# A change to a kernel

A Trainium2 kernel in raw Bass. Each change is traced through the code before it is run; then its result is given, and at the end why.

## The inputs

From the reference program:

~~~python
kernel_name = 'mk_xattn_seq_d2_seqx_r8_ae75f2'
~~~

The reference program's inputs, by name, type and shape:

~~~text
x: float32 [4, 256, 256]
ctx_2048: float32 [4, 256, 256]
mask_1x1xSxS2_fc1: float32 [1, 1, 256, 256]
mask_Bx1xSxS2_ff1: float32 [4, 1, 256, 256]
L0_xattn_ln1_s: float32 [256]
L0_xattn_ln1_b: float32 [256]
L0_xattn_w_qkv: float32 [256, 768]
L0_xattn_b_qkv: float32 [768]
L0_xattn_w_ao: float32 [256, 256]
L0_xattn_b_ao: float32 [256]
L0_xattn_ln2_s: float32 [256]
L0_xattn_ln2_b: float32 [256]
L0_xattn_w_q: float32 [256, 256]
L0_xattn_b_q: float32 [256]
L0_xattn_w_kv: float32 [256, 512]
L0_xattn_b_kv: float32 [512]
L0_xattn_w_co: float32 [256, 256]
L0_xattn_b_co: float32 [256]
L0_xattn_ln3_s: float32 [256]
L0_xattn_ln3_b: float32 [256]
L0_xattn_w1: float32 [256, 1024]
L0_xattn_b1: float32 [1024]
L0_xattn_w2: float32 [1024, 256]
L0_xattn_b2: float32 [256]
L1_xattn_ln1_scale: float32 [256]
L1_xattn_ln1_offset: float32 [256]
L1_xattn_wq1: float32 [256, 2048]
L1_xattn_bq1: float32 [2048]
L1_xattn_wk1: float32 [256, 2048]
L1_xattn_bk1: float32 [2048]
L1_xattn_wv1: float32 [256, 2048]
L1_xattn_bv1: float32 [2048]
L1_xattn_wo1: float32 [2048, 256]
L1_xattn_bo1: float32 [256]
L1_xattn_bias_k1: float32 [1, 1, 16, 128]
L1_xattn_bias_v1: float32 [1, 1, 16, 128]
L1_xattn_ln2_scale: float32 [256]
L1_xattn_ln2_offset: float32 [256]
L1_xattn_wq2: float32 [256, 2048]
L1_xattn_bq2: float32 [2048]
L1_xattn_wk2: float32 [256, 2048]
L1_xattn_bk2: float32 [2048]
L1_xattn_wv2: float32 [256, 2048]
L1_xattn_bv2: float32 [2048]
L1_xattn_wo2: float32 [2048, 256]
L1_xattn_bo2: float32 [256]
L1_xattn_bias_k2: float32 [1, 1, 16, 128]
L1_xattn_bias_v2: float32 [1, 1, 16, 128]
L1_xattn_ln_mlp_scale: float32 [256]
L1_xattn_ln_mlp_offset: float32 [256]
L1_xattn_w_fc1: float32 [256, 1024]
L1_xattn_b_fc1: float32 [1024]
L1_xattn_w_fc2: float32 [1024, 256]
L1_xattn_b_fc2: float32 [256]
~~~

## The kernel

This version passes the check below. Parts that the changes do not touch are left out, as marked.

~~~python
from contextlib import ExitStack
import concourse.bass as bass
import concourse.mybir as mybir
P = 128
B, S, D = 4, 256, 256
TOK = B * S
NT = TOK // P
KD = D // P
QT = S // P
H0, HD0 = 16, 16
H1, HD1 = 16, 128
FF = 1024
# ... lines 13 to 21 left out
SP = S + 2
# ... lines 23 to 32 left out
def build(nc, x_in, enc_in, mask_self, mask_cross, consts, vec_in, row_in, w_qkv_in, w_ao_in, w_q_in, w_kv_in,
          w_co_in, w1_in, w2_in, wf1_in, wf2_in, wqk_in, wv_in, wo_in, vb_in, out):
# ... lines 35 to 39 left out
    with ExitStack() as ctx:
        def sb(name, shape, dt=f32):
            return in_turn.enter_context(nc.sbuf_tensor(name, shape, dt))
        def sem(name):
            return ctx.enter_context(nc.semaphore(name))
        in_turn = ctx
        x_acc = sb("x_acc", [P, NT, D])
        encT = sb("encT", [P, KD, TOK], f32)
# ... lines 48 to 50 left out
        ident = const[:, 0:P]
        head_rows = [const[:, P + j:P + j + 1] for j in range(HG)]
        vec = sb("vec", [P, NVEC])
        row = sb("row", [1, len(ROWS), D])
        ones = sb("ones", [1, P])
        neg_half = sb("neg_half", [P, NT])
        zeros = sb("zeros", [P, 1])
        stats = sb("stats", [P, NT, 6])
        mean_var = sb("mean_var", [P, NT, 2])
        var_eps = sb("var_eps", [P, NT])
        rstd = sb("rstd", [P, NT])
        xn = sb("xn", [P, NT, D])
# ... lines 63 to 68 stand in the diff
        raw_vb = sb("raw_vb", [P, 2, 2 * HD1])
        bkh = sb("bkh", [P, PH * H1], f32r)
        bkl = sb("bkl", [P, PH * H1], f32r)
        in_turn = ExitStack()
        gelu_h = sb("gelu_h", [P, NF, CH], f32r)
        in_turn.close()
        in_turn = ctx
        ch = sb("ch", [P, 2, TOK], f32r)
        cl = sb("cl", [P, 2, TOK], f32r)
        first = ExitStack()
        in_turn = first
        w_qkv = sb("w_qkv", [P, KD, 3 * D])
        w_ao = sb("w_ao", [P, KD, D])
        w_q = sb("w_q", [P, KD, D])
        w_kv = sb("w_kv", [P, KD, 2 * D])
        w_co = sb("w_co", [P, KD, D])
# ... lines 85 to 91 left out
        msk_next, msk, pen = sb("msk_next", [P, QT, S]), sb("msk", [P, QT, S]), sb("pen", [P, QT, S])
# ... lines 93 to 107 left out
        w_down_h, w_down_l = sb("w_down_h", [P, NF, D], f32r), sb("w_down_l", [P, NF, D], f32r)
# ... lines 109 to 116 left out
        vh = sb("vh", [P, NT, 2 * HD1], f32r)
        vl = sb("vl", [P, NT, 2 * HD1], f32r)
        pr = [sb(f"pr{i}", [P, QT, S + 1]) for i in range(4)]
        wqk_h = [sb(f"wqk_h{i}", [P, 2, KD, HD1], f32r) for i in range(2)]
        wqk_l = [sb(f"wqk_l{i}", [P, 2, KD, HD1], f32r) for i in range(2)]
        wv_h = sb("wv_h", [P, KD, 2 * HD1], f32r)
        wv_l = sb("wv_l", [P, KD, 2 * HD1], f32r)
        wo_h = sb("wo_h", [P, 2, D], f32r)
        wo_l = sb("wo_l", [P, 2, D], f32r)
        v_bias = sb("v_bias", [P, 2 * HD1])
        vt = [sb(f"vt{i}", [P, 2, 2 * HD1]) for i in range(2)]
        mx = sb("mx", [P, 4, QT])
        nm = sb("nm", [P, 4, QT])
        sums = sb("sums", [P, 4, QT])
        rs = sb("rs", [P, 4, QT])
        pn = [sb(f"pn{i}", [P, QT, S]) for i in range(2)]
# ... lines 133 to 138 stand in the diff
        d_qk = [sem("d_qk0"), sem("d_qk1")]
        d_v, d_o, d_vb, d_out = sem("d_v"), sem("d_o"), sem("d_vb"), sem("d_out")
        init = sem("init")
        enc_mm, enc_ev = sem("enc_mm"), sem("enc_ev")
        enc_hi, enc_lo = sem("enc_hi"), sem("enc_lo")
        ln_st, ln_mv, ln_eps, ln_rstd, ln_xn = (sem(n) for n in ("ln_st", "ln_mv", "ln_eps", "ln_rstd", "ln_xn"))
        ln_mm, ln_ev = sem("ln_mm"), sem("ln_ev")
        h_hi, h_lo = sem("h_hi"), sem("h_lo")
        a_encb, a_mask = sem("a_encb"), sem("a_mask")
        a_qmm, a_qev, a_kmm, a_kev, a_vmm, a_vev = (sem(n) for n in ("a_qmm", "a_qev", "a_kmm", "a_kev", "a_vmm", "a_vev"))
        a_kp, a_s, a_t, a_u, a_p, a_rs, a_pn, a_tmm, a_tev, a_pv, a_cev = (sem(n) for n in (
            "a_kp", "a_s", "a_t", "a_u", "a_p", "a_rs", "a_pn", "a_tmm", "a_tev", "a_pv", "a_cev"))
        a_qhi, a_khi = sem("a_qhi"), sem("a_khi")
        a_zero = sem("a_zero")
        a_omm, a_x = sem("a_omm"), sem("a_x")
        m_up, m_gelu, m_ghi, m_glo, m_down, m_x = (sem(n) for n in ("m_up", "m_gelu", "m_ghi", "m_glo", "m_down", "m_x"))
        m_whi, m_wlo = sem("m_whi"), sem("m_wlo")
        w_qk, w_v, w_o, w_vb, kb = (sem(n) for n in ("w_qk", "w_v", "w_o", "w_vb", "kb"))
        g_mm, g_hi, g_lo = sem("g_mm"), sem("g_hi"), sem("g_lo")
        v_mm, v_t, v_hi, v_lo = sem("v_mm"), sem("v_t"), sem("v_hi"), sem("v_lo")
        s_mm, s_max, s_nm, s_exp, s_rs, s_pn = (sem(n) for n in ("s_mm", "s_max", "s_nm", "s_exp", "s_rs", "s_pn"))
        t_mm, t_hi, t_lo = sem("t_mm"), sem("t_hi"), sem("t_lo")
        pv_mm, c_hi, c_lo = sem("pv_mm"), sem("c_hi"), sem("c_lo")
        o_mm, o_x = sem("o_mm"), sem("o_x")
# ... lines 163 to 168 left out
        HALF = NT // 2
        def ln_l0(a, b):
            return (a, 2 * a, QT, 2 * b, 0)
        def ln_half(k, half):
            return (2 * B + 2 * k + half, 4 * B + NT * k + HALF * half, HALF, HALF * half, HALF * half)
        def before(a, kind, b):
            return (0, B - 1) if isinstance(a, int) and a == B else (kind, b - 1)
# ... lines 176 to 179 left out
        def held(eng, reg, value):
            if isinstance(value, int):
# ... lines 182 to 191 left out
                with eng.Fori(1, B - 1) as b:
                    attention(b + B, 1, b, False, (1, b + 1))
                attention(2 * B - 1, 1, B - 1, False, None)
            return loop
        def weight_part(i):
            if i < NF // 2:
                at = slice(i * 2 * P, (i + 1) * 2 * P)
                return tuple(w[:, :, at] for w in (w_up, w_up_h, w_up_l))
            at = slice(2 * i - NF, 2 * i - NF + 2)
            return tuple(w[:, at, :] for w in (w_down, w_down_h, w_down_l))
        block = ctx.enter_context(nc.Block())
# ... lines 203 to 213 stand in the diff
                for i in range(2):
                    if not first:
                        sp.wait_ge(w_qk, n * 4 + 2 * i - 2)
                    sp.dma_start(raw_qk[i][:, :, :, :], wqk_in[ds(n * 2 + i, 1)].rearrange(
                        "a p (c k m) -> p (a c) k m", c=2, k=KD)).then_inc(d_qk[i], 16)
                    if i == 0:
                        if not first:
                            sp.wait_ge(w_v, n * 2)
                        sp.dma_start(raw_v[:, :, :], wv_in[ds(n, 1)].rearrange(
                            "a p (k m) -> p (a k) m", k=KD)).then_inc(d_v, 16)
                        if not first:
                            sp.wait_ge(w_vb, n)
                        sp.dma_start(raw_vb[:, :, :], vb_in[ds(n, 1)].rearrange(
                            "a (c m) -> a c m", c=2).to_broadcast([P, 2, 2 * HD1])).then_inc(d_vb, 16)
                if not first:
                    sp.wait_ge(w_o, n * 2)
                sp.dma_start(raw_o[:, :, :], wo_in[ds(n, 1)].rearrange(
                    "a p (c m) -> p (a c) m", c=2)).then_inc(d_o, 16)
            load_pair(0, True)
            sp.wait_ge(a_mask, 2)
            sp.dma_start(msk_next[:, :, :], mask_cross[0:S, :].rearrange("(t p) k -> p t k", p=P)).then_inc(d_m, 16)
            with sp.Fori(1, B) as b:
                count = held(sp, count_reg, b * 2 + 2)
                sp.wait_ge(d_x, 16)
                sp.wait_ge(a_mask, count)
                sp.dma_start(msk_next[:, :, :], mask_cross[ds(b * S, S), :].rearrange(
                    "(t p) k -> p t k", p=P)).then_inc(d_m, 16)
            sp.wait_ge(m_wlo, NF)
            sp.dma_start(w_up[:, :, :], wf1_in.rearrange("(k p) n -> p k n", p=P)).then_inc(d_up2, 16)
            sp.dma_start(w_down[:, :, :], wf2_in.rearrange("(k p) n -> p k n", p=P)).then_inc(d_up2, 16)
            with sp.Fori(1, PH * PAIRS) as n:
                load_pair(n, False)
            for j in range(NT // 2):
                sp.wait_ge(m_x, NT // 2 + j + 1)
                sp.dma_start(out[2 * j * P:(2 * j + 2) * P, :].rearrange("(t p) d -> p t d", p=P),
                             x_acc[:, 2 * j:2 * j + 2, :]).then_inc(d_out, 16)
            sp.wait_ge(d_out, 16 * (NT // 2))
        @block.gpsimd
        def _(pool):
# ... lines 253 to 263 left out
            pool.tensor_scalar(bkh[:, :], vec[:, VEC["bias_k"]:VEC["bias_k"] + PH * H1], 1.0, 1.0,
                               ALU.mult, ALU.mult).then_inc(init, 1)
            pool.wait_ge(init, 4)
            pool.tensor_tensor(bkl[:, :], vec[:, VEC["bias_k"]:VEC["bias_k"] + PH * H1], bkh[:, :],
                               ALU.subtract).then_inc(init, 1)
            def layer_norm(call):
                c, t0, n, _, at = call
                count = held(pool, count_reg, t0 + n)
                pool.wait_ge(init, 3)
                pool.wait_ge(ln_mv, count)
                pool.tensor_scalar(var_eps[:, at:at + n], mean_var[:, at:at + n, 1], 1.0, EPS, ALU.mult,
# ... lines 275 to 281 stand in the diff
                    count = held(pool, count_reg, unit + 1)
                else:
                    count = None
                if isinstance(g, int) and g < 4:
                    used = None
                else:
                    used = held(pool, other_reg, g - 3)
                pool.wait_ge(init, 3)
                if count is not None:
                    pool.wait_ge(a_kev, count)
                if used is not None:
                    pool.wait_ge(a_s, used)
                for dst, src in ((kph, kxh), (kpl, kxl)):
                    pool.tensor_scalar(dst[h % 4][:, :], src[:, h // HG, :], head_rows[h % HG],
                                       -float(HD0) ** -0.5, ALU.mult, ALU.mult).then_inc(a_kp, 1)
            def normalise(g, h):
                count = held(pool, count_reg, g + 1)
                turned = None if isinstance(g, int) and g < 4 else held(pool, other_reg, g - 3)
# ... lines 300 to 306 left out
            def attention0(a, kind, b, first, next):
                g = a * H0
                if first:
                    layer_norm(ln_l0(0, 0))
                    key_rows(0, 0, 0)
                    key_rows(1, 1, 0)
                for s in range(H0):
                    if s + 2 < H0:
                        key_rows(g + s + 2, s + 2, a * 2 + (s + 2) // HG)
                    elif next is not None:
                        key_rows(g + s + 2, s + 2 - H0, a * 2 + 2)
                    if s >= 1:
                        normalise(g + s - 1, s - 1)
                    elif not first:
                        normalise(g - 1, H0 - 1)
# ... lines 322 to 327 stand in the diff
                        layer_norm(ln_half(0, 0))
                if next is None:
                    normalise(g + H0 - 1, H0 - 1)
            all_l0(attention0)(pool)
            def mlp_weights_lo(m, parts):
                for i in parts:
                    raw, hi, lo = weight_part(i)
                    pool.wait_ge(m_whi, NF * m + i + 1)
                    pool.tensor_tensor(lo, raw, hi, ALU.subtract).then_inc(m_wlo, 1)
            mlp_weights_lo(0, range(NF // 2))
            layer_norm(ln_half(0, 1))
            mlp_weights_lo(0, range(NF // 2, NF))
            pool.wait_ge(enc_hi, 1)
            pool.tensor_tensor(encTl[:, :, :], encT[:, :, :], encTh[:, :, :], ALU.subtract).then_inc(enc_lo, 1)
            layer_norm(ln_half(1, 0))
# ... lines 343 to 357 left out
            def key_bias(n, c, scores_done):
# ... lines 359 to 361 left out
                for dst, src in ((kh, bkh), (kl, bkl)):
                    pool.tensor_copy(dst[:, :, 2 * c:2 * c + 2, S:SP], src[:, ds(n * 2, 2)].unsqueeze(
# ... lines 364 to 377 left out
            def pair(n, first, last):
                for s in range(STEPS):
                    g = n * STEPS + s
                    if s >= 1 or not first:
                        norm(g - 1, (s - 1) % STEPS)
                    if s == 0:
                        key_bias(n, 1, g)
                    if s == 1 and not first:
                        value_lo(n, 1)
                    if s == 3:
                        value_lo(n, 2)
                    if not last:
                        if s == 2:
                            qk_lo(n + 1, 0)
                        if s == 4:
                            v_bias_(n + 1)
                            v_lo_(n + 1)
                    if s == 5:
                        o_lo_(n)
                        if not last:
                            key_bias(n + 1, 0, n * STEPS + 4)
                    if s == 6:
                        if not last:
                            qk_lo(n + 1, 1)
                        value_lo(n, 3)
                    if s == 7 and not last:
                        value_lo(n + 1, 0)
                if last:
                    norm(n * STEPS + STEPS - 1, STEPS - 1)
            with pool.Fori(0, PH) as ph:
                n0 = ph * PAIRS
# ... lines 409 to 411 left out
                layer_norm(ln_half(ph + 1, 1))
# ... lines 413 to 416 left out
                pair(n0, True, False)
                with pool.Fori(1, PAIRS - 1) as p:
                    pair(n0 + p, False, False)
                pair(n0 + (PAIRS - 1), False, True)
                layer_norm(ln_half(ph + 2, 0))
            mlp_weights_lo(1, range(NF // 2))
            layer_norm(ln_half(PH + 1, 1))
            mlp_weights_lo(1, range(NF // 2, NF))
        @block.scalar
        def _(act):
# ... lines 427 to 429 left out
            act.activation(v0[:, :, :, HD0:HD0 + P], zeros[:, 0:1].unsqueeze(2).unsqueeze(3).to_broadcast(
                [P, QT, H0, P]), ACT.Copy).then_inc(a_zero, 1)
            act.wait_ge(d_vec, 16)
            def ln_out(call, dst, banks, scale, offset):
                _, t0, n, _, at = call
                for j in range(n // 2):
# ... lines 436 to 442 left out
                    if dst is hT:
                        act.wait_ge(ln_ev, t0 + 2 * j + 2)
                        tokens = slice((at + 2 * j) * P, (at + 2 * j + 2) * P)
                        act.activation(hTh[:, :, tokens], hT[:, :, tokens], ACT.Copy).then_inc(h_hi, 1)
# ... lines 447 to 456 left out
            def vals(unit):
                u, m = unit
                act.wait_ge(a_vmm, u + 1)
                for t in range(QT):
                    act.activation(v0[:, t, m * HG:(m + 1) * HG, 0:HD0], bank[7 - m][:, t * P:(t + 1) * P].rearrange(
                        "p (h d) -> p h d", h=HG), ACT.Copy).then_inc(a_vev, 1)
# ... lines 463 to 467 left out
            def attention0(a, kind, b, first, next):
# ... lines 469 to 472 left out
                def pt(g, h):
                    act.wait_ge(a_tmm, g + 1)
                    if not (isinstance(g, int) and g < 2):
                        act.wait_ge(a_pv, g - 1)
                    act.activation(pt0[h % 2][:, :, :], bank[2 + h % 2][:, :], ACT.Copy).then_inc(a_tev, 1)
                if first:
                    normed(0, 0)
                    queries((0, 0), 0)
                    keys((0, 0), 0)
                    vals((0, 0))
                for s in range(H0):
                    if s >= TURN_LAG or not first:
                        pt(g + s - TURN_LAG, (s - TURN_LAG) % H0)
                    act.wait_ge(a_u, (g + s) * 2 + 2)
                    if not (isinstance(g, int) and g + s < 2):
                        act.wait_ge(a_pn, (g + s) * 2 - 2)
# ... lines 489 to 494 stand in the diff
                        keys((a * 2 + 1, 1), kind)
                    if s == 4:
                        vals((a * 2 + 1, 1))
                        if not first:
                            context((a * 2 - 1, 1), before(a, kind, b)[0])
                    if s == 7 and next is not None:
                        normed(a + 1, next[0])
                    if s == 9 and next is not None:
                        queries((a * 2 + 2, 0), next[0])
                    if s == 10 and next is not None:
                        keys((a * 2 + 2, 0), next[0])
                    if s == 12:
                        context((a * 2, 0), kind)
                        if next is not None:
                            vals((a * 2 + 2, 0))
                if next is None:
# ... lines 511 to 521 stand in the diff
                    if i == NF // 2:
                        ln_out(ln_half(call, 0), hT, (6, 7), scale, offset)
                    raw, hi, _ = weight_part(i)
                    act.activation(hi, raw, ACT.Copy).then_inc(m_whi, 1)
                for c in range(TOK // CH):
                    if c == 1:
                        ln_out(ln_half(call, c), hT, (6, 7), scale, offset)
                    for f in range(NF):
                        n = (2 * m + c) * NF + f
                        act.wait_ge(m_up, n + 1)
                        if n >= 2:
                            act.wait_ge(m_glo, n - 1)
# ... lines 534 to 536 left out
                        act.activation(gelu_h[:, f, :], gelu[f % 2][:, :], ACT.Copy).then_inc(m_ghi, 1)
# ... lines 538 to 555 left out
            def split_hi(hi, raw, loaded, count, s):
                act.wait_ge(loaded, count)
                act.activation(hi, raw, ACT.Copy).then_inc(s, 1)
# ... lines 559 to 567 left out
            def value_hi(n, j):
                act.wait_ge(v_t, PAST + n * 4 + j + 1)
                act.activation(vh[:, 2 * j:2 * j + 2, :], vt[j % 2][:, :, :], ACT.Copy).then_inc(v_hi, 1)
            def pt_hi(g, s):
                act.wait_ge(t_mm, PAST + g + 1)
                act.activation(pth[s % 2][:, :, :], bank[4][:, :], ACT.Copy).then_inc(t_hi, 1)
            def ctx_hi(g, s, n):
                hh, b = s % 2, s // 2
                count = held(act, count_reg, PAST + g + 1)
                act.wait_ge(d_vec, 16)
                act.wait_ge(pv_mm, count)
                act.activation(ch[:, hh, b * S:(b + 1) * S], bank[5][:, 0:S], ACT.Identity,
                               bias=col("bias_v", n * 2 + hh), scale=1.0).then_inc(c_hi, 1)
            def exps(g, s):
                act.wait_ge(s_nm, g + 1)
                for t in range(QT):
                    act.activation(pr[s % 4][:, t, :], bank[2 * (s % 2) + t][:, 0:S + 1], ACT.Exp,
                                   bias=nm[:, s % 4, t:t + 1], scale=float(HD1) ** -0.5,
                                   accum_out=sums[:, s % 4, t:t + 1]).then_inc(s_exp, 1)
            def normed_half(ph, half):
# ... lines 588 to 594 stand in the diff
                        proj_hi(n, s + 3)
                    elif s >= 5 and not last:
                        proj_hi(n + 1, s - 5)
                    elif s == 0 and not first:
                        proj_hi(n, 3)
                    if s >= 4:
                        ctx_hi(g - 4, s - 4, n)
                    elif not first:
                        ctx_hi(g - 4, s + 4, n - 1)
# ... lines 604 to 611 stand in the diff
                        v_weights(n + 1)
                    if s == 4:
                        o_weights(n)
                    if s == 5 and not last:
                        qk_weights(n + 1, 1, n * 8 + 8)
                    if s == 0 and not first:
                        value_hi(n, 1)
                    if s == 2:
                        value_hi(n, 2)
                    if s == 4:
                        value_hi(n, 3)
                    if s == 6 and not last:
                        value_hi(n + 1, 0)
            with act.Fori(0, PH) as ph:
                n0 = ph * PAIRS
                v_weights(n0)
# ... lines 628 to 641 stand in the diff
                pair(n, False, True)
                g = n * STEPS
                ctx_hi(g + 4, 4, n)
                pt_hi(g + 6, 0)
                ctx_hi(g + 5, 5, n)
                pt_hi(g + 7, 1)
                ctx_hi(g + 6, 6, n)
                ctx_hi(g + 7, 7, n)
            act.wait_ge(d_up2, 32)
            act.wait_ge(s_mm, PAST + PH * PAIRS * STEPS)
            mlp(PH + 1, 1, ACT.Gelu, lambda k: col("lnx_s", PH * 2 + k), lambda k: col("lnx_b", PH * 2 + k),
                lambda f: col("b_fc1", f))
        @block.vector
        def _(dve):
            count_reg = dve.alloc_register()
            other_reg = dve.alloc_register()
            start_counts(dve, v_t, c_lo, t_lo, g_lo, o_x)
            def ln_stats(call):
                c, t0, n, x0, at = call
                for t in range(n):
                    dve.bn_stats(stats[:, at + t, :], x_acc[:, ds(x0 + t, 1), :].rearrange(
# ... lines 663 to 669 stand in the diff
                c, t0, n, x0, at = call
                dve.wait_ge(ln_rstd, c + 1)
                if not (isinstance(c, int) and c == 0):
                    dve.wait_ge(ln_mm, t0 // 2 if n == QT or (isinstance(c, int) and c == 2 * B) else
                                (t0 - HALF) // 2)
                for t in range(n):
                    dve.tensor_scalar(xn[:, at + t, :], x_acc[:, ds(x0 + t, 1), :].rearrange("p a d -> p (a d)"),
                                      mean_var[:, at + t, 0:1], rstd[:, at + t:at + t + 1], ALU.subtract,
                                      ALU.mult).then_inc(ln_xn, 1)
            def layer_norm(call):
                ln_stats(call)
                ln_rows(call)
# ... lines 682 to 691 left out
            def take_mask(i, a):
                if i > 0:
                    loaded = held(dve, count_reg, i * 16 + 16)
                    used = held(dve, other_reg, a * (2 * H0))
                    dve.wait_ge(d_x, 16)
                    dve.wait_ge(a_u, used)
                    dve.wait_ge(d_m, loaded)
                else:
                    dve.wait_ge(d_m, 16)
                dve.tensor_copy(msk[:, :, :], msk_next[:, :, :]).then_inc(a_mask, 1)
                dve.tensor_scalar(pen[:, :, :], msk_next[:, :, :], -MASKED, MASKED, ALU.mult,
                                  ALU.add).then_inc(a_mask, 1)
                dve.wait_ge(a_mask, i * 2 + 2)
            def add_out0(a, b):
                dve.wait_ge(a_omm, a + 1)
                xs = x_acc[:, ds(b * QT, QT), :]
# ... lines 708 to 711 left out
            def attention0(a, kind, b, first, next):
                if first:
                    layer_norm(ln_l0(0, 0))
# ... lines 715 to 719 left out
                for s in range(H0):
# ... lines 721 to 729 left out
                    dve.wait_ge(a_s, g + 1)
                    dve.tensor_tensor(tm[s % 2][:, :, :].rearrange("p t k -> p (t k)"), bank[s % 2][:, :],
                                      msk[:, :, :].rearrange("p t k -> p (t k)"), ALU.mult).then_inc(a_t, 1)
                    count = held(dve, count_reg, g + 1)
                    used = None if isinstance(g, int) and g < 2 else held(dve, other_reg, g * 2 - 2)
                    dve.wait_ge(a_mask, 2)
                    if used is not None:
                        dve.wait_ge(a_p, used)
                    dve.wait_ge(a_t, count)
                    for t in range(QT):
                        dve.tensor_tensor_reduce(um[s % 2][:, t, :], tm[s % 2][:, t, :], pen[:, t, :], 1.0,
# ... lines 741 to 746 stand in the diff
                            dve.wait_ge(d_x, 16)
                            dve.wait_ge(a_x, count)
                        ln_stats(ln_l0(a + 1, next[1]))
                    if s == 6 and next is not None:
                        ln_rows(ln_l0(a + 1, next[1]))
                    if s == 4 and next is None:
                        dve.wait_ge(a_x, a - 1)
                        ln_stats(ln_half(0, 0))
                    if s == 6 and next is None:
                        ln_rows(ln_half(0, 0))
                    if s == 7 and not first:
                        add_out0(a - 1, before(a, kind, b)[1])
                if next is None:
# ... lines 760 to 769 stand in the diff
                    dve.wait_ge(h_hi, 4 * call + 2 * half + j + 1)
                    at = slice((2 * half + j) * S, (2 * half + j + 1) * S)
                    dve.tensor_tensor(hTl[:, :, at], hT[:, :, at], hTh[:, :, at], ALU.subtract).then_inc(h_lo, 1)
            def mlp(call, m):
                ln_stats(ln_half(call, 1))
                if m == 0:
                    dve.tensor_copy(encTh[:, :, :], encT[:, :, :]).then_inc(enc_hi, 1)
                hT_lo(call, 0)
                for c in range(TOK // CH):
                    for f in range(NF):
                        n = (2 * m + c) * NF + f
                        if c == 0 and f == 3:
                            ln_rows(ln_half(call, 1))
                        if c == 1 and f == 5 and m == 0:
                            ln_rows(ln_half(1, 0))
# ... lines 785 to 789 left out
                    for j in range(2):
                        g = 2 * (2 * m + c) + j
                        dve.wait_ge(m_down, g + 1)
                        xs = x_acc[:, 4 * c + 2 * j:4 * c + 2 * j + 2, :]
                        dve.tensor_tensor(xs, xs, bank[4 + j][:, :].rearrange("p (t d) -> p t d", t=2),
                                          ALU.add).then_inc(m_x, 1)
                    if c == 0 and m == 0:
                        dve.wait_ge(m_x, 2)
                        ln_stats(ln_half(1, 0))
            mlp(0, 0)
            dve.wait_ge(m_x, NT // 2)
# ... lines 801 to 839 left out
            def add_out(n, j):
                dve.wait_ge(o_mm, PAST + n * 4 + j + 1)
                xs = x_acc[:, 2 * j:2 * j + 2, :]
                dve.tensor_tensor(xs, xs, bank[7][:, :].rearrange("p (t d) -> p t d", t=2),
                                  ALU.add).then_inc(o_x, 1)
            def pair(n, first, last, ph=None):
                for s in range(STEPS):
                    g = n * STEPS + s
                    if s >= 1 or not first:
                        row_recip(g - 1, (s - 1) % 4)
                    if 1 <= s <= 4:
                        proj_lo(n, s + 3)
                    elif s >= 5 and not last:
                        proj_lo(n + 1, s - 5)
                    elif s == 0 and not first:
                        proj_lo(n, 3)
                    row_max(g, s)
                    if s == 0 and first:
                        hT_lo(ph + 1, 1)
                    if s >= 4:
                        ctx_lo(g - 4, s - 4, n)
                    elif not first:
                        ctx_lo(g - 4, s + 4, n - 1)
                    if s >= 2 or not first:
                        pt_lo(g - 2, s % 2)
                    if s in (1, 3):
                        values(n, 2 + s // 2)
                    elif s in (5, 7) and not last:
                        values(n + 1, s // 2 - 2)
                    elif s in (0, 2, 4) and not first:
                        add_out(n - 1, 1 + s // 2)
                    elif s == 6:
                        add_out(n, 0)
            with dve.Fori(0, PH) as ph:
                n0 = ph * PAIRS
                ln_stats(ln_half(ph + 1, 1))
                values(n0, 0)
                proj_lo(n0, 0)
                ln_rows(ln_half(ph + 1, 1))
                values(n0, 1)
                hT_lo(ph + 1, 0)
# ... lines 881 to 883 left out
                pair(n0, True, False, ph)
                with dve.Fori(1, PAIRS - 1) as p:
                    pair(n0 + p, False, False)
                n = n0 + (PAIRS - 1)
                pair(n, False, True)
# ... lines 889 to 897 left out
                dve.wait_ge(d_x, 16)
                dve.wait_ge(o_x, whole)
                ln_stats(ln_half(ph + 2, 0))
                add_out(n, 2)
                ctx_lo(g + 7, 7, n)
                ln_rows(ln_half(ph + 2, 0))
                add_out(n, 3)
                dve.wait_ge(o_x, PAST + (n0 + PAIRS) * 4)
            mlp(PH + 1, 1)
        @block.tensor
        def _(pe):
            count_reg = pe.alloc_register()
# ... lines 910 to 916 stand in the diff
                return pe.matmul(dst, lh, rl, start=False, stop=stop)
            def transposes(src, j, bk, signal):
                for k in range(KD):
                    for t in range(2):
# ... lines 921 to 930 stand in the diff
                    pe.wait_ge(ln_xn, t0 + 2 * j + 2)
                    transposes(xn, at // 2 + j, banks[j], ln_mm)
            def mm_bias(dst, r, first=True):
                pe.matmul(dst, ones[0:1, :], row[0:1, ds(r, 1), :].rearrange("p a d -> p (a d)"),
                          start=first, stop=False)
            def source(kind):
                return ((w_qkv, D, 2 * D, hb), (w_kv, 0, D, encb))[kind]
            def queries(unit, kind):
                u, m = unit
                wq = (w_qkv, w_q)[kind]
                for k in range(KD):
# ... lines 942 to 944 left out
            def keys(unit, kind):
                u, m = unit
                w, koff, _, src = source(kind)
                for k in range(KD):
                    last = pe.matmul(bank[6 + m][:, 0:S], w[:, k, koff + m * P:koff + (m + 1) * P], src[:, k, :],
                                     start=(k == 0), stop=(k == KD - 1))
                last.then_inc(a_kmm, 1)
            def vals(unit, kind):
                u, m = unit
                w, _, voff, src = source(kind)
                for t in range(QT):
                    for k in range(KD):
                        last = pe.matmul(bank[7 - m][:, t * P:(t + 1) * P], src[:, k, t * P:(t + 1) * P],
                                         w[:, k, voff + m * P:voff + (m + 1) * P], start=(k == 0), stop=(k == KD - 1))
                last.then_inc(a_vmm, 1)
            def scores0(a, s):
# ... lines 961 to 964 left out
                if not (isinstance(g, int) and g < 2):
# ... lines 966 to 970 left out
            def turn0(g, h):
                pe.wait_ge(a_pn, g * 2 + 2)
                if not (isinstance(g, int) and g < 2):
# ... lines 974 to 979 left out
            def pv0(a, h):
                g, m, j = a * H0 + h, h // HG, h % HG
                if j == 0:
                    pe.wait_ge(a_vev, a * 4 + 2 * m + 2)
                    if not (isinstance(a, int) and a == 0):
# ... lines 985 to 993 left out
            def out0(a, kind, t):
                if t == 0:
                    pe.wait_ge(a_cev, a * 2 + 2)
                    if not (isinstance(a, int) and a == 0):
                        pe.wait_ge(a_x, a)
                mm_bias(bank[7][:, t * D:(t + 1) * D], kind)
                for k in range(KD):
                    last = pe.matmul(bank[7][:, t * D:(t + 1) * D], ct0[:, k, t * P:(t + 1) * P],
                                     (w_ao, w_co)[kind][:, k, :], start=False, stop=(k == KD - 1))
                if t == QT - 1:
                    last.then_inc(a_omm, 1)
            def attention0(a, kind, b, first, next):
# ... lines 1006 to 1016 stand in the diff
                    elif not first:
                        turn0(a * H0 + s - TURN_LAG, s - TURN_LAG + H0)
                    if s >= PV_LAG:
# ... lines 1020 to 1025 stand in the diff
                        pe.wait_ge(a_vev, a * 4 + 2)
                        keys((a * 2 + 1, 1), kind)
                    if s == 3:
                        pe.wait_ge(a_qev, a * 2 + 2)
                        vals((a * 2 + 1, 1), kind)
                    if s == 5:
                        pe.wait_ge(a_kev, a * 2 + 2)
                    if s in (5, 6) and not first:
                        out0(a - 1, before(a, kind, b)[0], s - 5)
                    if next is not None:
                        if s == 7:
                            pe.wait_ge(a_vev, a * 4 + 4)
                            layer_norm(ln_l0(a + 1, 0), (6,))
# ... lines 1039 to 1042 left out
                            queries((a * 2 + 2, 0), next[0])
                        if s == 10:
                            if next[0] == 1:
                                pe.wait_ge(a_encb, a - (B - 2))
                            keys((a * 2 + 2, 0), next[0])
                        if s == 12:
                            pe.wait_ge(a_qev, a * 2 + 3)
                            vals((a * 2 + 2, 0), next[0])
                if next is None:
                    for s in range(H0, H0 + PV_LAG):
                        if s - TURN_LAG < H0:
                            turn0(a * H0 + s - TURN_LAG, s - TURN_LAG)
# ... lines 1055 to 1061 stand in the diff
            all_l0(attention0)(pe)
            def mlp(call, m, bias_row):
                layer_norm(ln_half(call, 0), (6, 7))
                for c in range(TOK // CH):
                    pe.wait_ge(h_lo, 4 * call + 2 * c + 2)
                    for f in range(NF):
                        n = (2 * m + c) * NF + f
                        if c > 0 or f >= 4:
                            pe.wait_ge(m_gelu, n - 3)
                        if c == 0 and f % 2 == 0:
                            pe.wait_ge(m_wlo, NF * m + f // 2 + 1)
                        at = slice(f * P, (f + 1) * P)
# ... lines 1074 to 1078 left out
                    if c == 0:
                        layer_norm(ln_half(call, 1), (6, 7))
                        pe.wait_ge(m_wlo, NF * m + NF)
                    for j in range(2):
                        if c > 0:
                            pe.wait_ge(m_x, 2 * (2 * m + c) + j - 1)
                        for t in range(2):
                            dst = bank[4 + j][:, t * D:(t + 1) * D]
# ... lines 1087 to 1139 left out
            def attn_out(n, j, free, count, bias_row=None):
# ... lines 1141 to 1145 left out
                for t in range(2):
                    at = (2 * j + t) * P
                    dst = bank[7][:, t * D:(t + 1) * D]
# ... lines 1149 to 1154 left out
            def pair(n, first, last, bias_row=None, halves_split=None):
# ... lines 1156 to 1198 left out
                        pe.wait_ge(g_lo, PAST + n * 8 + 4 + s)
                        proj(n, 4 + s)
                    elif not last:
                        if s % 2 == 0:
                            pe.wait_ge(w_qk, n * 4 + s + 2)
                        pe.wait_ge(g_lo, PAST + n * 8 + 4 + s)
                        proj(n + 1, s - 4)
                    if s >= 3:
                        pv(g - 3, s - 3, n)
                    elif not first:
                        pv(g - 3, s + 5, n - 1)
# ... lines 1210 to 1221 stand in the diff
                proj(n0, 2, 5)
                pe.wait_ge(h_lo, ph * 4 + 6)
                proj(n0, 1, 4)
                pe.wait_ge(g_lo, PAST + n0 * 8 + 1)
                proj(n0, 3)
                pe.wait_ge(g_lo, PAST + n0 * 8 + 2)
                pe.wait_ge(v_t, PAST + n0 * 4 + 2)
                layer_norm(ln_half(ph + 1, 1), (7, 5))
                pair(n0, True, False, halves_split=ph * 4 + 8)
                with pe.Fori(1, PAIRS - 1) as p:
                    pair(n0 + p, False, False)
                n = n0 + (PAIRS - 1)
                pair(n, False, True, ph + 3)
# ... lines 1235 to 1238 left out
                attn_out(n, 1, o_x, n * 4 + 1, ph + 3)
                pv(g + 6, 6, n)
                attn_out(n, 2, o_x, n * 4 + 2, ph + 3)
                pv(g + 7, 7, n)
                attn_out(n, 3, o_x, n * 4 + 3, ph + 3)
            pe.wait_ge(o_x, PAST + PH * PAIRS * 4)
            mlp(PH + 1, 1, 5)
def kernel(**inputs):
# ... lines 1247 to 1256 left out
    packs = {
        "ln1_s": L0["ln1_s"], "ln1_b": L0["ln1_b"], "bq_s": bqkv[:D], "bk_s": bqkv[D:2 * D], "bv_s": bqkv[2 * D:],
        "ln2_s": L0["ln2_s"], "ln2_b": L0["ln2_b"], "bq_c": L0["b_q"], "bk_c": bkv[:D], "bv_c": bkv[D:],
# ... lines 1260 to 1277 left out
    wo = _np.stack([L1[f"wo{i}"].reshape(PAIRS, 2, HD1, D).transpose(0, 2, 1, 3) for i in (1, 2)])
    wo = wo.reshape(PH * PAIRS, P, 2 * D)
    vb = _np.stack([_np.stack([L1[f"bv{i}"].reshape(PAIRS, 2 * HD1), L1[f"bias_v{i}"].reshape(PAIRS, 2 * HD1)],
                              axis=1) for i in (1, 2)]).reshape(PH * PAIRS, 4 * HD1)
    feeds = {
        "x": a["x"].reshape(TOK, D), "enc": a["ctx_2048"].reshape(TOK, D),
        "mask_self": a["mask_1x1xSxS2_fc1"].reshape(S, S), "mask_cross": a["mask_Bx1xSxS2_ff1"].reshape(B * S, S),
        "consts": consts, "vec": vec, "row": row,
        "w_qkv": L0["w_qkv"], "w_ao": L0["w_ao"], "w_q": L0["w_q"], "w_kv": L0["w_kv"], "w_co": L0["w_co"],
# ... lines 1287 to 1295 left out
    out = nc.dram_tensor("out_x", (TOK, D), _mybir.dt.float32, kind="ExternalOutput").ap()
    build(nc, *args, out)
    r = _run(nc, [arrays], core_ids=[0])
    return r.results[0]["out_x"].reshape(B, S, D)
~~~

## The check

Each version is built for the chip and then run in the instruction-level simulator with its race detector on. The run must end, and the outputs must be finite and agree with the reference within bounds. A version can fail by a data race, a semaphore race, a deadlock, NaN or inf, wrong values, a read of memory that it has not written, or a refusal by the build. The simulator fills memory that was never written with NaN and refuses most reads of bytes that still belong to an earlier tile.

## Change 1, to the kernel above

~~~diff
--- before.py
+++ after.py
@@ -63,6 +63,7 @@
         w_up = sb("w_up", [P, KD, FF])
         w_down = sb("w_down", [P, NF, D])
         hT = sb("hT", [P, KD, TOK])
+        enc_tok = hT[:, :, :].rearrange("p k (h n) -> p (k h) n", n=D)
         raw_qk = [sb(f"raw_qk{i}", [P, 2, KD, HD1]) for i in range(2)]
         raw_v = sb("raw_v", [P, KD, 2 * HD1])
         raw_o = sb("raw_o", [P, 2, D])
@@ -133,6 +134,7 @@
         pth = [sb(f"pth{i}", [P, QT, S], f32r) for i in range(2)]
         ptl = [sb(f"ptl{i}", [P, QT, S], f32r) for i in range(2)]
         bank = [ctx.enter_context(nc.psum_tensor(f"bank{i}", [P, CH], f32)) for i in range(8)]
+        d_x0 = sem("d_x0")
         d_x, d_enc, d_const, d_vec, d_row = sem("d_x"), sem("d_enc"), sem("d_const"), sem("d_vec"), sem("d_row")
         d_m, d_w0, d_up = sem("d_m"), sem("d_w0"), sem("d_up")
         d_up2 = sem("d_up2")
@@ -203,11 +205,14 @@
         @block.sync
         def _(sp):
             count_reg = sp.alloc_register()
-            sp.dma_start(x_acc[:, :, :], x_in.rearrange("(t p) d -> p t d", p=P)).then_inc(d_x, 16)
-            sp.dma_start(xn[:, :, :], enc_in.rearrange("(t p) d -> p t d", p=P)).then_inc(d_enc, 16)
-            for wt, src in ((w_qkv, w_qkv_in), (w_ao, w_ao_in), (w_q, w_q_in), (w_kv, w_kv_in), (w_co, w_co_in)):
+            x_tiles = x_in.rearrange("(t p) d -> p t d", p=P)
+            sp.dma_start(x_acc[:, 0:QT, :], x_tiles[:, 0:QT, :]).then_inc(d_x0, 16)
+            sp.dma_start(w_qkv[:, :, :], w_qkv_in.rearrange("(k p) n -> p k n", p=P)).then_inc(d_w0, 16)
+            sp.dma_start(msk_next[:, :, :], mask_self.rearrange("(t p) k -> p t k", p=P)).then_inc(d_m, 16)
+            sp.dma_start(x_acc[:, QT:NT, :], x_tiles[:, QT:NT, :]).then_inc(d_x, 16)
+            sp.dma_start(enc_tok, enc_in.rearrange("(t p) d -> p t d", p=P)).then_inc(d_enc, 16)
+            for wt, src in ((w_ao, w_ao_in), (w_q, w_q_in), (w_kv, w_kv_in), (w_co, w_co_in)):
                 sp.dma_start(wt[:, :, :], src.rearrange("(k p) n -> p k n", p=P)).then_inc(d_w0, 16)
-            sp.dma_start(msk_next[:, :, :], mask_self.rearrange("(t p) k -> p t k", p=P)).then_inc(d_m, 16)
             sp.dma_start(w_up[:, :, :], w1_in.rearrange("(k p) n -> p k n", p=P)).then_inc(d_up, 16)
             sp.dma_start(w_down[:, :, :], w2_in.rearrange("(k p) n -> p k n", p=P)).then_inc(d_up, 16)
             def load_pair(n, first):
@@ -275,7 +280,6 @@
                                    ALU.add).then_inc(ln_eps, 1)
                 pool.wait_ge(ln_eps, c + 1)
                 pool.tensor_tensor(rstd[:, at:at + n], var_eps[:, at:at + n], neg_half[:, 0:n], ALU.pow).then_inc(ln_rstd, 1)
-            pool.wait_ge(enc_ev, 2 * NT // 2)
             pool.wait_ge(d_const, 16)
             def key_rows(g, h, unit):
                 if h % HG == 0:
@@ -322,6 +326,7 @@
                     if s == 5 and next is not None:
                         layer_norm(ln_l0(a + 1, 0))
                         if next[0] == 1:
+                            pool.wait_ge(enc_ev, NT)
                             pool.wait_ge(a_vmm, a * 2 + 2)
                             pool.tensor_copy(encb[:, :, :], encT[:, :, ds(next[1] * S, S)]).then_inc(a_encb, 1)
                     if s == 5 and next is None:
@@ -489,6 +494,11 @@
                     for t in range(QT):
                         act.activation(p0[s % 2][:, t, :], um[s % 2][:, t, :], ACT.Exp, bias=umin[:, s % 2, t:t + 1],
                                        scale=-1.0, accum_out=psum0[:, s % 4, t:t + 1]).then_inc(a_p, 1)
+                    if first and s < NT // 2:
+                        act.wait_ge(enc_mm, s + 1)
+                        for k in range(KD):
+                            act.activation(encT[:, k, 2 * s * P:(2 * s + 2) * P], bank[5][:, k * S:(k + 1) * S],
+                                           ACT.Copy).then_inc(enc_ev, 1)
                     if s == 1:
                         queries((a * 2 + 1, 1), kind)
                     if s == 2:
@@ -511,11 +521,6 @@
                     for s in range(TURN_LAG):
                         pt(g + H0 + s - TURN_LAG, H0 + s - TURN_LAG)
                     context((a * 2 + 1, 1), kind)
-            for j in range(NT // 2):
-                act.wait_ge(enc_mm, j + 1)
-                for k in range(KD):
-                    act.activation(encT[:, k, 2 * j * P:(2 * j + 2) * P], bank[j % 2][:, k * S:(k + 1) * S],
-                                   ACT.Copy).then_inc(enc_ev, 1)
             all_l0(attention0)(act)
             def mlp(call, m, func, scale, offset, bias):
                 for i in range(NF):
@@ -588,7 +593,7 @@
                 call = ln_half(ph + 1, half)
                 ln_out(call, hT, ((2, 3), (7, 5))[half], lambda k: col("lnx_s", ph * 2 + k),
                        lambda k: col("lnx_b", ph * 2 + k))
-            def pair(n, first, last, ph=None):
+            def pair(n, first, last):
                 for s in range(STEPS):
                     g = n * STEPS + s
                     if 1 <= s <= 4:
@@ -604,8 +609,6 @@
                     if s >= 2 or not first:
                         pt_hi(g - 2, s % 2)
                     exps(g, s)
-                    if s == 0 and first:
-                        normed_half(ph, 1)
                     if s == 1 and not last:
                         qk_weights(n + 1, 0, n * 8 + 6)
                     if s == 3 and not last:
@@ -628,14 +631,15 @@
                 qk_weights(n0, 0, n0 * 8)
                 act.wait_ge(w_qk, n0 * 4 + 2)
                 qk_weights(n0, 1, n0 * 8)
+                normed_half(ph, 0)
                 value_hi(n0, 0)
                 proj_hi(n0, 0)
-                normed_half(ph, 0)
                 value_hi(n0, 1)
                 proj_hi(n0, 2, 1, 5)
                 proj_hi(n0, 1, 2, 4)
                 proj_hi(n0, 3)
-                pair(n0, True, False, ph)
+                normed_half(ph, 1)
+                pair(n0, True, False)
                 with act.Fori(1, PAIRS - 1) as p:
                     pair(n0 + p, False, False)
                 n = n0 + (PAIRS - 1)
@@ -663,7 +667,7 @@
                         "p a d -> p (a d)")).then_inc(ln_st, 1)
                 for t in range(n):
                     count = held(dve, count_reg, t0 + t + 1)
-                    dve.wait_ge(d_x, 16)
+                    dve.wait_ge(d_x0, 16)
                     dve.wait_ge(ln_st, count)
                     dve.bn_aggr(mean_var[:, at + t, :], stats[:, at + t, :]).then_inc(ln_mv, 1)
             def ln_rows(call):
@@ -741,6 +745,8 @@
                                                  3.0e38, ALU.add, ALU.min, umin[:, s % 2, t:t + 1]).then_inc(a_u, 1)
                     if s >= 1 or not first:
                         row_sums(g - 1, (s - 1) % H0)
+                    if s == 4 and first:
+                        dve.wait_ge(d_x, 16)
                     if s == 4 and next is not None:
                         if next[0] == 1:
                             count = held(dve, count_reg, a - 2)
@@ -760,10 +766,9 @@
                     row_sums(a * H0 + H0 - 1, H0 - 1)
                     add_out0(a, b)
                     dve.wait_ge(a_x, a + 1)
-            dve.wait_ge(d_x, 16)
+            dve.wait_ge(d_x0, 16)
             dve.wait_ge(d_vec, 16)
             dve.wait_ge(d_const, 16)
-            dve.wait_ge(enc_mm, NT // 2)
             all_l0(attention0)(dve)
             def hT_lo(call, half):
                 for j in range(2):
@@ -910,7 +915,6 @@
             other_reg = pe.alloc_register()
             start_counts(pe, s_mm, g_mm, v_mm, o_mm, pv_mm, t_mm)
             pe.wait_ge(d_const, 16)
-            pe.wait_ge(d_enc, 16)
             def mm3(dst, lh, ll, rh, rl, start, stop):
                 pe.matmul(dst, lh, rh, start=start, stop=False)
                 pe.matmul(dst, ll, rh, start=False, stop=False)
@@ -921,10 +925,6 @@
                         last = pe.transpose(bank[bk][:, k * S + t * P:k * S + (t + 1) * P],
                                             src[:, 2 * j + t, k * P:(k + 1) * P], ident)
                 last.then_inc(signal, 1)
-            for j in range(NT // 2):
-                if j >= 2:
-                    pe.wait_ge(enc_ev, 2 * (j - 1))
-                transposes(xn, j, j % 2, enc_mm)
             def layer_norm(call, banks):
                 _, t0, n, _, at = call
                 for j in range(n // 2):
@@ -1006,11 +1006,14 @@
                 if first:
                     layer_norm(ln_l0(0, 0), (6,))
                     pe.wait_ge(ln_ev, 2)
+                    pe.wait_ge(d_w0, 16)
                     queries((0, 0), 0)
                     keys((0, 0), 0)
                     pe.wait_ge(a_qev, 1)
                     vals((0, 0), 0)
                 for s in range(H0):
+                    if isinstance(a, int) and a == 0 and s == 4:
+                        pe.wait_ge(d_w0, 5 * 16)
                     scores0(a, s)
                     if s >= TURN_LAG:
                         turn0(a * H0 + s - TURN_LAG, s - TURN_LAG)
@@ -1020,6 +1023,12 @@
                         pv0(a, s - PV_LAG)
                     elif not first:
                         pv0(a - 1, s - PV_LAG + H0)
+                    if first and s < NT // 2:
+                        if s == 0:
+                            pe.wait_ge(d_enc, 16)
+                        else:
+                            pe.wait_ge(enc_ev, 2 * s)
+                        transposes(enc_tok, s, 5, enc_mm)
                     if s == 1:
                         queries((a * 2 + 1, 1), kind)
                     if s == 2:
@@ -1055,7 +1064,6 @@
                         pv0(a, s - PV_LAG)
                     for t in range(QT):
                         out0(a, kind, t)
-            pe.wait_ge(d_w0, 5 * 16)
             pe.wait_ge(d_row, 16)
             pe.wait_ge(init, 3)
             pe.wait_ge(a_zero, 1)
@@ -1210,12 +1218,12 @@
             pe.wait_ge(enc_lo, 1)
             with pe.Fori(0, PH) as ph:
                 n0 = ph * PAIRS
+                layer_norm(ln_half(ph + 1, 0), (2, 3))
                 pe.wait_ge(w_v, n0 * 2 + 2)
                 values(n0, 0, o_x, n0 * 4)
                 pe.wait_ge(w_qk, n0 * 4 + 2)
                 pe.wait_ge(g_lo, PAST + n0 * 8)
                 proj(n0, 0)
-                layer_norm(ln_half(ph + 1, 0), (2, 3))
                 values(n0, 1, v_t, n0 * 4 + 1)
                 pe.wait_ge(w_qk, n0 * 4 + 4)
                 pe.wait_ge(m_x, 4)
~~~

### Trace

1. Hunks in order.
- Names: `enc_tok` is a view of `hT`, and `d_x0` is a new semaphore.
- Sync queue: x is split into tiles 0:2 (`d_x0`) and 2:8 (`d_x`). `w_qkv` goes second (`d_w0`), then the mask (`d_m`). enc goes to `enc_tok` instead of `xn`, then the four other layer-0 weights go out on `d_w0`.
- Pool: `enc_ev` wait moved from the prologue to just before the `encb` copy, as `enc_ev >= NT`.
- Scalar: encoder evacuation moved into steps 0 to 3 of the first attention, on bank 5. `normed_half(ph, 0)` and `normed_half(ph, 1)` both move earlier.
- Vector: `d_x0` replaces `d_x` at the start and in `ln_stats`, a `d_x` wait is added at s == 4, and the `enc_mm` wait is removed.
- Tensor: the prologue `d_enc` wait, the encoder transposes and `d_w0 >= 80` are removed. Added are `d_w0 >= 16` before `queries((0, 0), 0)`, `d_w0 >= 80` at a == 0, s == 4, and transposes into bank 5 at steps 0 to 3. `layer_norm(ln_half(ph + 1, 0), (2, 3))` moves before `values`.

2. The view. `hT` is [128, 2, 1024]. With n = 256, h = 4 and (k h) = 8, so `enc_tok` is [128, 8, 256], unit step, 2048 elements per partition, matching the enc source. Partitions stay in dim 0. Does anything touch `hT` before the encoder transposes end? Its first printed writer is `ln_out` in `mlp(0, ...)`, on the Scalar queue after `act.wait_ge(enc_mm, s + 1)` with s = 3. That wait closes the overwrite.

3. x in two parts. Vector waits `d_x0 >= 16` before `bn_stats` of tiles 0 and 1. Tiles 2 and 3 are read by `ln_stats(ln_l0(a + 1, next[1]))` at s == 4, behind `if s == 4 and first: dve.wait_ge(d_x, 16)`. Each of these two semaphores has a single DMA in the prologue, so 16 means that its one transfer has landed. Later batches follow on the same queue.

4. The mask. `d_m` gets 16 from the self mask. The next DMA on `d_m` is issued after `sp.wait_ge(a_mask, 2)`, and that count comes from Vector after `dve.wait_ge(d_m, 16)`. The two are never in flight together, so moving the first one earlier costs nothing.

5. The layer-0 weights. The sync queue now issues, without any wait among them:
`sp.dma_start(w_qkv[:, :, :], ...).then_inc(d_w0, 16)`, the mask, x rest and enc on other semaphores, then `for wt, src in ((w_ao, w_ao_in), (w_q, w_q_in), (w_kv, w_kv_in), (w_co, w_co_in))` with `.then_inc(d_w0, 16)` each.
Five DMAs share `d_w0`, 80 in total. Before the change the only printed wait on it was for 80, which no subset can meet.

The new wait is `pe.wait_ge(d_w0, 16)`, followed by `queries((0, 0), 0)` and `keys((0, 0), 0)`, which read `w_qkv`. Can 16 be reached with part of `w_qkv` outstanding? Each DMA's 16 is made of single increments from up to 16 DMA engines that finish independently. Suppose 15 engines have posted for `w_qkv` and one lags; an engine that is ahead posts its `w_ao` increment, and the count is 16. The weight bytes of the lagging engine are then not in SBUF. The Trainium skill's page "DMA: Bandwidth & Descriptors" describes this case: two DMAs in flight on one semaphore can fill each other's count, and completion is not FIFO per issuing engine.

Does anything else hold back `w_ao`? The sync engine has no `wait_ge` between the first DMA and the loop, and the mask, x and enc transfers in between are issued, not awaited. Is PE itself held by something that implies `w_qkv` landed? It waits on `d_const`, `d_row`, `init`, `a_zero`, then `ln_xn` and `ln_ev`. These derive from `d_x0`, `d_vec`, `d_const` and compute, none from `w_qkv`. Nothing rescues the wait. It is a wait that increments of five unordered DMAs can meet, and it stands in the program on every schedule, even where `w_qkv` happens to land first.

6. The later `pe.wait_ge(d_w0, 5 * 16)` at s == 4 of a == 0 needs all five increments. First uses: `w_ao` in `out0(a - 1, ...)`, in attention 1, and `w_q`, `w_kv` in the last self attention, for the cross layer. Those reads are covered. `queries` and `keys` at s == 1 and s == 2, and `vals` at s == 3, read `w_qkv` ahead of the wait for 80, but behind `d_enc >= 16` at s == 0.

7. Encoder transposes. PE s = 0: `scores0`, `d_enc >= 16`, transposes to bank 5, `enc_mm` = 1. Scalar s = 0: exps after `a_u`, then `enc_mm >= 1`, two copies, `enc_ev` = 2. PE s = 1 waits `enc_ev >= 2`; s = 2 waits 4; s = 3 waits 6. Scalar s = 3 ends at 8. Scalar at step s needs `scores0(a, s)`, which PE issues before its own step-s transposes, so no cycle forms. Bank 5's other layer-0 users may be `pv0` and `context`, whose bank lines are left out; the printed part of `pv0` starts its second group at h = 8, well after step 3.

8. Readers of `encT`. Pool waits `enc_ev >= NT` = 8, equal to 4 × KD. Vector's `encTh` copy in `mlp` comes after many waits on later Scalar work (`a_p` counts), and Scalar's queue is in order. The removed `enc_mm` wait on Vector guarded `xn`, which enc no longer occupies.

9. Layer-1 reorder. For ph = 0, banks 2 and 3 last held up-projection results. The preceding down matmuls need split gelu values, so those banks were read. PE order is now LN half 0, values 0, proj 0; Scalar takes `normed_half(ph, 0)`, `value_hi`, `proj_hi` in that order. Half 1: PE issues it after `proj(n0, 3)` and before `pair`; Scalar takes it after `proj_hi(n0, 3)` and before `pair`. Vector's `ln_rows` for half 1 comes ahead of `values(n0, 1)`. No cycle shows in printed lines; bank choices inside `proj` and `values` are left out.

10. Weighing. The `d_w0 >= 16` wait of step 5 is met first, near the beginning of PE's work, and is independent of timing. A data race on `w_qkv` is its consequence, but the root is the shared semaphore and a partial count. The remaining moves close. The forecast is a semaphore race reported on `d_w0`.

Verdict before the run: it fails with a semaphore race (chance of passing: 4 in 100).

### Result

The version failed with a semaphore race.

~~~text
SemaphoreRace: PE (I-6779) waits for semaphore $107 d_w0 >= 16, which can be met by SP (I-54) (incremented it to 16) and also by SP (I-61) (incremented it to 80): on hardware the wait may pass after either.
~~~

## Trying a fix

Step 5 of the trace found this fault: SP I-54 is the w_qkv transfer, I-61 the last of the four that share d_w0, and PE I-6779 is the wait for 16. The first weight needs its own semaphore; the other four then total 64.

~~~diff
--- before.py
+++ after.py
@@ -136,4 +136,5 @@
         bank = [ctx.enter_context(nc.psum_tensor(f"bank{i}", [P, CH], f32)) for i in range(8)]
         d_x0 = sem("d_x0")
+        d_wqkv = sem("d_wqkv")
         d_x, d_enc, d_const, d_vec, d_row = sem("d_x"), sem("d_enc"), sem("d_const"), sem("d_vec"), sem("d_row")
         d_m, d_w0, d_up = sem("d_m"), sem("d_w0"), sem("d_up")
@@ -208,5 +209,5 @@
             x_tiles = x_in.rearrange("(t p) d -> p t d", p=P)
             sp.dma_start(x_acc[:, 0:QT, :], x_tiles[:, 0:QT, :]).then_inc(d_x0, 16)
-            sp.dma_start(w_qkv[:, :, :], w_qkv_in.rearrange("(k p) n -> p k n", p=P)).then_inc(d_w0, 16)
+            sp.dma_start(w_qkv[:, :, :], w_qkv_in.rearrange("(k p) n -> p k n", p=P)).then_inc(d_wqkv, 16)
             sp.dma_start(msk_next[:, :, :], mask_self.rearrange("(t p) k -> p t k", p=P)).then_inc(d_m, 16)
             sp.dma_start(x_acc[:, QT:NT, :], x_tiles[:, QT:NT, :]).then_inc(d_x, 16)
@@ -1007,5 +1008,5 @@
                     layer_norm(ln_l0(0, 0), (6,))
                     pe.wait_ge(ln_ev, 2)
-                    pe.wait_ge(d_w0, 16)
+                    pe.wait_ge(d_wqkv, 16)
                     queries((0, 0), 0)
                     keys((0, 0), 0)
@@ -1014,5 +1015,5 @@
                 for s in range(H0):
                     if isinstance(a, int) and a == 0 and s == 4:
-                        pe.wait_ge(d_w0, 5 * 16)
+                        pe.wait_ge(d_w0, 4 * 16)
                     scores0(a, s)
                     if s >= TURN_LAG:
~~~

Only the w_qkv transfer raises d_wqkv, so 16 means that all of it landed. The four other weights raise d_w0 to 64, which only their whole sum can meet; leaving 80 there would deadlock. One more semaphore is needed. A second fault could still show in the encoder transposes on bank 5 or in the moved layer-1 norms, where bank uses are partly left out, but the printed orders close. Chance of passing: 85 in 100.

The patched version passed the check.

The pass confirms the separate count for `w_qkv` and the total of 64 for the other four; the patched version was not run on a chip. It is a cure, gives up no overlap or part of the change, and adds one semaphore. "The last of the four that share d_w0" is inexact: five shared it in the failing version. "Needs its own semaphore" is too strong: holding back the other four until `w_qkv` lands would also do.

## Why change 1 failed

The deciding rule comes from the message and the Trainium skill's page "DMA: Bandwidth & Descriptors": where several transfers can be in flight together on one semaphore, a wait on that semaphore shows that a given one has landed only if its count needs every increment of all of them. Before the change, `pe.wait_ge(d_w0, 5 * 16)` ahead of all PE reads of these weights was such a wait. A chip would be exposed too: a lagging engine's share of `w_qkv` could be stale. How often was not run.

The trace in hindsight. The forecast was right, and step 5 decided it. The numbers hold when recounted: 5 × 16 = 80 in step 5, `enc_ev` 4 × 2 = 8 = `NT` in steps 7 and 8, and the `[128, 8, 256]` view of 2048 elements in step 2.

Step 7 rested on left-out lines for bank 5's other users, and step 9 for what banks 2 and 3 held and for `proj` and `values`. The failing run says nothing of these. The patched version keeps those moves and passed, so the simulator found no fault in them; on a chip they were not run. The trace named no second fault.

To carry over. When a wait asks for only a part of the total of a semaphore that several DMAs raise, for instance because a change put it in place of a wait for the full total, check that nothing but the needed transfer can supply any of that part while that transfer is in flight; if others can, give the early transfer its own semaphore or hold the others back until it has landed.
